# Ordering of the per-step `cols` loads in the recurrent block: the SP load path and the Vector engine's beta stage

A Trainium2 kernel in raw Bass, reviewed for correctness before it was run.

## The reference

~~~python
import numpy as np
import jax
import jax.numpy as jnp
def _softmax(x, axis=-1):
    return jax.nn.softmax(x, axis=axis)
def _gelu(x):
    return jax.nn.gelu(x, approximate=True)
def _silu(x):
    return jax.nn.silu(x)
def _sigmoid(x):
    return jax.nn.sigmoid(x)
def _layernorm(x, axis=-1, eps=1e-05):
    m = jnp.mean(x, axis=axis, keepdims=True)
    v = jnp.var(x, axis=axis, keepdims=True)
    return (x - m) / jnp.sqrt(v + eps)
def _scatter_add(tgt, idx, src, axis=0):
    return tgt.at[idx].add(src)
def _segment_sum(src, seg, n):
    return jax.ops.segment_sum(src, seg, n)
kernel_name = 'mk_recurrent_d1_jaxref_r8_b64d6f'
def setup_inputs(seed: int=0):
    np.random.seed(seed)
    _w = jnp.asarray
    def _L0_attn_setup():
        import jax, jax.numpy as jnp
        import numpy as np
        NV, NK, DK, DV, KC = (32, 16, 128, 128, 4)
        EPS = 1e-06
        def _silu(x):
            return x * jax.nn.sigmoid(x)
        def _l2norm(x):
            return x * jax.lax.rsqrt(jnp.sum(x * x, axis=-1, keepdims=True) + EPS)
        def _gated_delta_rule(q, k, v, g, beta):
            tm = lambda x: jnp.moveaxis(x, 1, 0)
            B, T, H = (q.shape[0], q.shape[1], q.shape[2])
            S0 = jnp.zeros((B, H, q.shape[-1], v.shape[-1]), q.dtype)
            def step(S, xs):
                qt, kt, vt, gt, bt = xs
                S = S * jnp.exp(gt)[..., None, None]
                kS = jnp.einsum('bhk,bhkv->bhv', kt, S)
                S = S + bt[..., None, None] * kt[..., :, None] * (vt - kS)[..., None, :]
                o = jnp.einsum('bhk,bhkv->bhv', qt, S)
                return (S, o)
            _, o = jax.lax.scan(step, S0, (tm(q), tm(k), tm(v), tm(g), tm(beta)))
            return jnp.moveaxis(o, 0, 1)
        key = jax.random.key(seed)
        ks = jax.random.split(key, 10)
        B, T, D = (2, 512, 256)
        key_dim, value_dim = (NK * DK, NV * DV)
        conv_dim = 2 * key_dim + value_dim
        s = 0.02
        return {'hidden_states': jax.random.normal(ks[0], (B, T, D), jnp.float32), 'W_qkv': jax.random.normal(ks[1], (D, conv_dim), jnp.float32) * s, 'W_z': jax.random.normal(ks[2], (D, value_dim), jnp.float32) * s, 'W_b': jax.random.normal(ks[3], (D, NV), jnp.float32) * s, 'W_a': jax.random.normal(ks[4], (D, NV), jnp.float32) * s, 'conv_w': jax.random.normal(ks[5], (conv_dim, KC), jnp.float32) * 0.2, 'dt_bias': jnp.ones((NV,), jnp.float32), 'A_log': jnp.log(jax.random.uniform(ks[6], (NV,), jnp.float32, 0.5, 16.0)), 'norm_w': jnp.ones((DV,), jnp.float32), 'W_out': jax.random.normal(ks[7], (value_dim, D), jnp.float32) * s}
    _L0_attn_in = _L0_attn_setup()
    def _L0_ffn_setup():
        import jax, jax.numpy as jnp
        import numpy as np
        H = 256
        I_MOE = 176
        I_SH = 704
        E = 8
        TOP_K = 2
        B, S = (1, 256)
        def _silu_and_mul(gu, inter):
            return jax.nn.silu(gu[..., :inter]) * gu[..., inter:]
        key = jax.random.key(seed)
        ks = jax.random.split(key, 7)
        sc = 0.02
        return {'hidden_states': jax.random.normal(ks[0], (B, S, H), jnp.float32), 'W_router': jax.random.normal(ks[1], (E, H), jnp.float32) * sc, 'W_sgate': jax.random.normal(ks[2], (1, H), jnp.float32) * sc, 'Ws_gate_up': jax.random.normal(ks[3], (H, 2 * I_SH), jnp.float32) * sc, 'Ws_down': jax.random.normal(ks[4], (I_SH, H), jnp.float32) * sc, 'We_gate_up': jax.random.normal(ks[5], (E, H, 2 * I_MOE), jnp.float32) * sc, 'We_down': jax.random.normal(ks[6], (E, I_MOE, H), jnp.float32) * sc}
    _L0_ffn_in = _L0_ffn_setup()
    _d = {'L0_attn_hidden_states': _L0_attn_in['hidden_states'], 'L0_attn_W_qkv': _L0_attn_in['W_qkv'], 'L0_attn_W_z': _L0_attn_in['W_z'], 'L0_attn_W_b': _L0_attn_in['W_b'], 'L0_attn_W_a': _L0_attn_in['W_a'], 'L0_attn_conv_w': _L0_attn_in['conv_w'], 'L0_attn_dt_bias': _L0_attn_in['dt_bias'], 'L0_attn_A_log': _L0_attn_in['A_log'], 'L0_attn_norm_w': _L0_attn_in['norm_w'], 'L0_attn_W_out': _L0_attn_in['W_out'], 'L0_ffn_W_router': _L0_ffn_in['W_router'], 'L0_ffn_W_sgate': _L0_ffn_in['W_sgate'], 'L0_ffn_Ws_gate_up': _L0_ffn_in['Ws_gate_up'], 'L0_ffn_Ws_down': _L0_ffn_in['Ws_down'], 'L0_ffn_We_gate_up': _L0_ffn_in['We_gate_up'], 'L0_ffn_We_down': _L0_ffn_in['We_down']}
    _x0 = _d['L0_attn_hidden_states']
    _d['L0_attn_hidden_states'] = jax.random.normal(jax.random.fold_in(jax.random.key(seed), 1), (4, 512, 256), dtype=_x0.dtype)
    del _x0
    return _d
def reference(L0_attn_hidden_states, L0_attn_W_qkv, L0_attn_W_z, L0_attn_W_b, L0_attn_W_a, L0_attn_conv_w, L0_attn_dt_bias, L0_attn_A_log, L0_attn_norm_w, L0_attn_W_out, L0_ffn_W_router, L0_ffn_W_sgate, L0_ffn_Ws_gate_up, L0_ffn_Ws_down, L0_ffn_We_gate_up, L0_ffn_We_down):
    def _L0_attn_ref(hidden_states, W_qkv, W_z, W_b, W_a, conv_w, dt_bias, A_log, norm_w, W_out):
        import jax, jax.numpy as jnp
        import numpy as np
        NV, NK, DK, DV, KC = (32, 16, 128, 128, 4)
        EPS = 1e-06
        def _silu(x):
            return x * jax.nn.sigmoid(x)
        def _l2norm(x):
            return x * jax.lax.rsqrt(jnp.sum(x * x, axis=-1, keepdims=True) + EPS)
        def _gated_delta_rule(q, k, v, g, beta):
            tm = lambda x: jnp.moveaxis(x, 1, 0)
            B, T, H = (q.shape[0], q.shape[1], q.shape[2])
            S0 = jnp.zeros((B, H, q.shape[-1], v.shape[-1]), q.dtype)
            def step(S, xs):
                qt, kt, vt, gt, bt = xs
                S = S * jnp.exp(gt)[..., None, None]
                kS = jnp.einsum('bhk,bhkv->bhv', kt, S)
                S = S + bt[..., None, None] * kt[..., :, None] * (vt - kS)[..., None, :]
                o = jnp.einsum('bhk,bhkv->bhv', qt, S)
                return (S, o)
            _, o = jax.lax.scan(step, S0, (tm(q), tm(k), tm(v), tm(g), tm(beta)))
            return jnp.moveaxis(o, 0, 1)
        B, T, D = hidden_states.shape
        key_dim, value_dim = (NK * DK, NV * DV)
        mixed = hidden_states @ W_qkv
        z = (hidden_states @ W_z).reshape(B, T, NV, DV)
        beta = jax.nn.sigmoid(hidden_states @ W_b)
        a = hidden_states @ W_a
        g = -jnp.exp(A_log) * jax.nn.softplus(a + dt_bias)
        xp = jnp.pad(mixed, ((0, 0), (KC - 1, 0), (0, 0)))
        conv = sum((xp[:, i:i + T, :] * conv_w[:, i] for i in range(KC)))
        mixed = _silu(conv)
        q, k, v = jnp.split(mixed, [key_dim, 2 * key_dim], axis=-1)
        q = q.reshape(B, T, NK, DK)
        k = k.reshape(B, T, NK, DK)
        v = v.reshape(B, T, NV, DV)
        rep = NV // NK
        q = jnp.repeat(q, rep, axis=2)
        k = jnp.repeat(k, rep, axis=2)
        q = _l2norm(q) * DK ** (-0.5)
        k = _l2norm(k)
        o = _gated_delta_rule(q, k, v, g, beta)
        var = jnp.mean(o * o, axis=-1, keepdims=True)
        o = o * jax.lax.rsqrt(var + 1e-06) * norm_w * _silu(z)
        return o.reshape(B, T, value_dim) @ W_out
    def _L0_ffn_ref(hidden_states, W_router, W_sgate, Ws_gate_up, Ws_down, We_gate_up, We_down):
        import jax, jax.numpy as jnp
        import numpy as np
        H = 256
        I_MOE = 176
        I_SH = 704
        E = 8
        TOP_K = 2
        B, S = (1, 256)
        def _silu_and_mul(gu, inter):
            return jax.nn.silu(gu[..., :inter]) * gu[..., inter:]
        orig_shape = hidden_states.shape
        x = hidden_states.reshape(-1, H)
        T = x.shape[0]
        logits = x @ W_router.T
        probs = jax.nn.softmax(logits.astype(jnp.float32), axis=-1)
        rw, sel = jax.lax.top_k(probs, TOP_K)
        rw = rw.astype(x.dtype)
        combine = jnp.zeros((T, E), x.dtype).at[jnp.arange(T)[:, None], sel].add(rw)
        sh = _silu_and_mul(x @ Ws_gate_up, I_SH) @ Ws_down
        shared_out = sh * jax.nn.sigmoid(x @ W_sgate.T)
        gu = jnp.einsum('th,ehi->eti', x, We_gate_up)
        h = _silu_and_mul(gu, I_MOE)
        eo = jnp.einsum('eti,eih->eth', h, We_down)
        sparse_out = jnp.einsum('eth,te->th', eo, combine)
        return (shared_out + sparse_out).reshape(orig_shape)
    x = L0_attn_hidden_states
    xn = _layernorm(x, axis=-1)
    s = _L0_attn_ref(xn, L0_attn_W_qkv, L0_attn_W_z, L0_attn_W_b, L0_attn_W_a, L0_attn_conv_w, L0_attn_dt_bias, L0_attn_A_log, L0_attn_norm_w, L0_attn_W_out)
    g = _silu(_L0_ffn_ref(xn, L0_ffn_W_router, L0_ffn_W_sgate, L0_ffn_Ws_gate_up, L0_ffn_Ws_down, L0_ffn_We_gate_up, L0_ffn_We_down))
    x = x + s * g
    return x
_drawn_inputs = setup_inputs
def setup_inputs(seed=0):
    import zlib
    import numpy as np
    out = dict(_drawn_inputs(seed))
    spreads = {'L0_attn_dt_bias': (1.0, 0.6), 'L0_attn_norm_w': (1.0, 0.6)}
    factors = {'L0_attn_W_qkv': 8.0,
     'L0_attn_W_z': 8.0,
     'L0_attn_W_b': 8.0,
     'L0_attn_W_a': 8.0,
     'L0_attn_conv_w': 8.0,
     'L0_attn_A_log': 8.0,
     'L0_attn_W_out': 8.0,
     'L0_ffn_W_router': 8.0,
     'L0_ffn_W_sgate': 8.0,
     'L0_ffn_Ws_gate_up': 8.0,
     'L0_ffn_Ws_down': 8.0,
     'L0_ffn_We_gate_up': 8.0,
     'L0_ffn_We_down': 8.0}
    for name, (base, spread) in spreads.items():
        noise = np.random.default_rng([zlib.crc32(name.encode()), seed]).standard_normal(out[name].shape)
        drawn = base * np.exp(spread * noise) if base else spread * noise
        out[name] = jnp.asarray(drawn.astype(out[name].dtype))
    for name, factor in factors.items():
        out[name] = (out[name] * factor).astype(out[name].dtype)
    return out
~~~

## The kernel before

This version failed with a semaphore race:

~~~text
SemaphoreRace: Pool (I-5525) waits for semaphore $137 cols_in >= 16, which can be met by SP (I-1180) (incremented it to 16) and also by SP (I-1221) (incremented it to 32): on hardware the wait may pass after either.
~~~

Parts that the change does not touch are left out, as marked.

~~~python
from contextlib import ExitStack
import numpy as np
import concourse.bass as bass
from concourse import mybir
F32 = mybir.dt.float32
ALU = mybir.AluOpType
ACT = mybir.ActivationFunctionType
AX = mybir.AxisListType
P = 128
BASE = 4
BATCH, T, D = 4, 512, 256
KT = D // P
NV, NK, KC = 32, 16, 4
REP = NV // NK
C = 128
NC_ = T // C
TILES = BATCH * NC_
U = REP * NC_
STEPS = NK * BATCH
UNITS = STEPS * U
E, I_MOE, I_SH = 8, 176, 704
F = E * I_MOE + I_SH
FT = -(-F // P)
NSMALL = 2 * NV + E + 1
LN_EPS, L2_EPS, RMS_EPS = 1e-5, 1e-6, 1e-6
LOG_DECAY_MIN = -110.0
Q = P // 4
H = P // 2
LEVELS = (2, 4, 8, 16)
NL = len(LEVELS)
BETA, GAM, NGAM, WSUF, GAMC, LOGD = range(6)
KINDS = 6
# ... lines 33 to 41 left out
IDENT, UPTO, AFTER, ONES = (P * k for k in range(4))
IDQ, MERGE1 = 4 * P, 4 * P + Q
MERGE2 = MERGE1 + Q
IOTA = MERGE2 + NL * Q
NCONST = IOTA + E
def prepare_block(nc, x, small_w, decay_rows, keep, comb_rows):
    cst, xnT, prep = keep["cst"], keep["xnT"], keep["prep"]
    with ExitStack() as ctx:
        def sb(name, shape, dt=F32):
            return ctx.enter_context(nc.sbuf_tensor(name, shape, dt))
        def sem(name):
            return ctx.enter_context(nc.semaphore(name))
# ... lines 54 to 81 left out
        ps_t = [ctx.enter_context(nc.psum_tensor(f"ps_t{k}", [P, 512], F32)) for k in range(2)]
        ps_s = [ctx.enter_context(nc.psum_tensor(f"ps_s{k}", [P, 512], F32)) for k in range(2)]
        ps_g = [ctx.enter_context(nc.psum_tensor(f"ps_g{k}", [P, 512], F32)) for k in range(3)]
# ... lines 85 to 266 left out
def ffn_block(nc, wg_dram, wu_dram, wd_dram, keep, comb_rows):
# ... lines 268 to 276 left out
    GROUPS = ((0, 1), (1, 4), (4, 9), (9, FT))
    comb_v = comb_rows.rearrange("(t e) c -> t e c", e=E + 1)
    with ExitStack() as ctx:
        def sb(name, shape, dt=F32):
            return ctx.enter_context(nc.sbuf_tensor(name, shape, dt))
        def sem(name):
            return ctx.enter_context(nc.semaphore(name))
# ... lines 284 to 289 left out
        ps_g = [ctx.enter_context(nc.psum_tensor(f"fps_g{k}", [P, 512], F32)) for k in range(2)]
        ps_u = [ctx.enter_context(nc.psum_tensor(f"fps_u{k}", [P, 512], F32)) for k in range(2)]
        ps_o = [ctx.enter_context(nc.psum_tensor(f"fps_o{k}", [P, 512], F32)) for k in range(2)]
# ... lines 293 to 363 left out
def recurrent_block(nc, x, w_in_dram, w_z_dram, w_out_dram, norm_dram, keep, out):
    cst, xnT, prep, gate = keep["cst"], keep["xnT"], keep["prep"], keep["gate"]
    with ExitStack() as ctx:
        def sb(name, shape, dt=F32):
            return ctx.enter_context(nc.sbuf_tensor(name, shape, dt))
        def sem(name):
            return ctx.enter_context(nc.semaphore(name))
        acc = sb("acc", [P, TILES, D])
        w_in = sb("w_in", [P, KT * 4 * P + 4 * KC])
        w_z = sb("w_z", [P, KT, REP * P])
        w_out = sb("w_out", [P, REP, D])
        w_outn = sb("w_outn", [P, REP, D])
        norm_w = sb("norm_w", [P, 1])
        cols = [sb(f"cols{k}", [P, KINDS * U]) for k in range(BATCH)]
        eps8 = sb("eps8", [P, U])
        mhalf8 = sb("mhalf8", [P, U])
        half4 = sb("half4", [P, NC_])
        scale8 = sb("scale8", [P, U])
        inv128 = sb("inv128", [P, U])
        gmat = sb("gmat", [P, U, C])
        decay = sb("decay", [P, U, C])
        decay_b = sb("decay_b", [P, U, C])
        conv = sb("conv", [P, 4, T])
        mixed = sb("mixed", [P, 2, T])
        q_sq, k_sq = sb("q_sq", [P, NC_]), sb("k_sq", [P, NC_])
        q_t, k_t = sb("q_t", [P, NC_]), sb("k_t", [P, NC_])
        q_rinv, k_norm, k_inv2 = sb("q_rinv", [P, NC_]), sb("k_norm", [P, NC_]), sb("k_inv2", [P, NC_])
        beta_k2 = sb("beta_k2", [P, U])
        wsuf_b = sb("wsuf_b", [P, U])
        q_scale = [sb(f"q_scale{k}", [P, U]) for k in range(2)]
        q_mean2 = [sb(f"q_mean2{k}", [P, U]) for k in range(2)]
        qkT = [sb(f"qkT{k}", [P, 2, T]) for k in range(2)]
        v = [sb(f"v{k}", [P, U, P]) for k in range(2)]
        kw = [sb(f"kw{k}", [P, U, P]) for k in range(2)]
        scores = [sb(f"scores{k}", [P, U, C]) for k in range(2)]
        bmat = sb("bmat", [P, U, C])
        bq = sb("bq", [P, U, Q])
        bq1 = sb("bq1", [P, U, Q])
        bqs = [sb(f"bqs{k}", [P, U, Q]) for k in range(2)]
        xq = sb("xq", [P, U, Q])
        xqT = sb("xqT", [P, U, Q])
        wq = sb("wq", [P, U, Q])
        wh = sb("wh", [P, U, H])
        inv = [sb(f"inv{k}", [P, U, C]) for k in range(2)]
        invT = sb("invT", [P, U, H])
        state = sb("state", [P, REP * P])
        resid = sb("resid", [P, REP * P])
        from_state = sb("from_state", [P, REP * P])
        upd = sb("upd", [P, REP * P])
        o = sb("o", [P, NC_, REP * P])
        o_sq = sb("o_sq", [P, U])
        o_t = sb("o_t", [P, U])
        o_n = sb("o_n", [P, U])
        o_r = sb("o_r", [P, U])
        z = sb("z", [P, NC_, REP * P])
        gated = sb("gated", [P, NC_, REP * P])
        gatedT = sb("gatedT", [P, REP, T])
        ps = [ctx.enter_context(nc.psum_tensor(f"rps{k}", [P, 512], F32)) for k in range(8)]
        TRI, SCAN, OUT = 0, 6, 7
        ORDER = (1, 0, 2, 3)
        PROJ_BANK = (2, 1, 1, 5)
        TOK_BANK = (1, 3, 4, 2)
        KK_BANK, QK_BANK, HALF_BANK = 4, 2, 5
        GT_BANK, OUT_BANK, Z_BANK, D_BANK = (0, 2), (3, 1), (5, 3), (4, 2)
        cols_in, win_in, wz_in, wout_in, norm_in, diag_in, full_in = (
            sem(s) for s in ("cols_in", "win_in", "wz_in", "wout_in", "norm_in", "diag_in", "full_in"))
        init, passed, pe_passed, pool_passed = sem("init"), sem("passed"), sem("pe_passed"), sem("pool_passed")
        proj_ps, q_ps, k_ps, v_ps, kk_ps, qk_ps, d_ps = (
            sem(s) for s in ("proj_ps", "q_ps", "k_ps", "v_ps", "kk_ps", "qk_ps", "d_ps"))
        wq_ps, xq_ps, w32_ps, x32_ps, w64_ps, x64_ps = (
            sem(s) for s in ("wq_ps", "xq_ps", "w32_ps", "x32_ps", "w64_ps", "x64_ps"))
        z_ps, ks_ps, qs_ps, u_ps, s_ps, o_ps, gT_ps, out_ps = (
            sem(s) for s in ("z_ps", "ks_ps", "qs_ps", "u_ps", "s_ps", "o_ps", "gT_ps", "out_ps"))
        decay_done, conv0_done, mixed_done, ksq_done, qsq_done, v_done = (
            sem(s) for s in ("decay_done", "conv0_done", "mixed_done", "ksq_done", "qsq_done", "v_done"))
        wq_done, w32_done, w64_done = (sem(s) for s in ("wq_done", "w32_done", "w64_done"))
        z_done, fs_done, upd_done, osq_done, gT_done, wout_done = (
            sem(s) for s in ("z_done", "fs_done", "upd_done", "osq_done", "gT_done", "wout_done"))
        tap_done, b_done, m_done, kw_done, beta_done = (
            sem(s) for s in ("tap_done", "b_done", "m_done", "kw_done", "beta_done"))
        xq_done, xqT_done, x32_done, x64_done = (sem(s) for s in ("xq_done", "xqT_done", "x32_done", "x64_done"))
        r_done, st_done, o_done, gated_done, acc_done = (sem(s) for s in ("r_done", "st_done", "o_done", "gated_done", "acc_done"))
        g_done, k_pow, q_pow, db_done, x0_done, bqs_done, hide_done, o_pow = (
            sem(s) for s in ("g_done", "k_pow", "q_pow", "db_done", "x0_done", "bqs_done", "hide_done", "o_pow"))
        x_in, stored, final = sem("x_in"), sem("stored"), sem("final")
        XT = NL + 1
        BLOCKS = tuple(slice(k * Q, (k + 1) * Q) for k in range(P // Q))
        conv_flat = conv[:, :, :].rearrange("p a n -> p (a n)")
        x_back = [conv_flat[:, 0:NC_ * D], conv_flat[:, NC_ * D:2 * NC_ * D],
                  mixed[:, :, :].rearrange("p a n -> p (a n)"), gmat[:, :, :].rearrange("p a n -> p (a n)")]
        block = ctx.enter_context(nc.Block())
        def counts(i, b):
            return lambda k: i * (k * BATCH) + k * b + BASE
        @block.sync
        def _(sp):
            sp.dma_start(norm_w[:, :], norm_dram).then_inc(norm_in, 16)
            sp.dma_start(w_in[:, :], w_in_dram[0]).then_inc(win_in, 16)
            sp.dma_start(w_z[:, :, :], w_z_dram[0]).then_inc(wz_in, 16)
            sp.dma_start(w_out[:, :, :], w_out_dram[0]).then_inc(wout_in, 16)
            sp.dma_start(cols[0][:, :], prep[:, 0:1, :]).then_inc(cols_in, 16)
            sp.sem_inc(full_in, BASE)
            with sp.Fori(0, NK) as i:
                for b in range(BATCH):
                    p = b % 2
                    n = counts(i, b)
                    def after(signal, value):
                        sp.wait_ge(signal, sp.snap(value))
                        sp.sem_inc(passed, 1)
                    step = sp.snap(i * BATCH + (b + 1))
                    after(upd_done, n(4))
                    after(st_done, n(5))
                    after(fs_done, n(6))
                    after(kw_done, n(2))
                    sp.dma_start(cols[(b + 1) % BATCH][:, :], prep[:, bass.ds(step, 1), :]).then_inc(cols_in, 16)
                    if b == 0:
                        after(wout_done, i + 1)
                        sp.dma_start(w_out[:, :, :], w_out_dram[bass.ds(i, 1)].rearrange("o p v n -> (o p) v n")).then_inc(wout_in, 16)
                    after(b_done, n(2) + 2)
                    for rows in BLOCKS:
                        sp.dma_start(bq[rows, :, :], bmat[rows, :, rows]).then_inc(diag_in, 16)
                    if b == BATCH - 1:
                        after(proj_ps, n(4) + 4)
                        after(tap_done, n(12) + 12)
                        head = sp.snap(i + 1)
                        sp.dma_start(w_in[:, :], w_in_dram[bass.ds(head, 1)].rearrange("o p n -> (o p) n")).then_inc(win_in, 16)
                    if b == 0:
                        after(z_ps, n(2) + 2)
                        sp.dma_start(w_z[:, :, :], w_z_dram[bass.ds(i, 1)].rearrange("o p k n -> (o p) k n")).then_inc(wz_in, 16)
                    after(xqT_done, n(XT) + XT)
                    for rows in BLOCKS[:2]:
                        sp.dma_start(invT[rows, :, rows], xqT[rows, :, :]).then_inc(full_in, 16)
                    for rows in BLOCKS:
                        sp.dma_start(inv[p][rows, :, rows], xq[rows, :, :]).then_inc(full_in, 16)
            for k, (used, count) in enumerate(((ksq_done, 1), (qsq_done, 1), (v_ps, 2), (d_ps, 2))):
                sp.wait_ge(used, (STEPS + (used is d_ps)) * count + BASE)
                sp.wait_ge(mixed_done, STEPS * 4 + BASE)
                sp.dma_start(x_back[k].rearrange("p (c d) -> p c d", c=NC_),
                             x[k].rearrange("(c p) d -> p c d", p=P)).then_inc(x_in, 16)
            sp.wait_ge(final, BATCH)
            for b in range(BATCH):
                sp.dma_start(out[b].rearrange("(c p) d -> p c d", p=P), acc[:, b * NC_:(b + 1) * NC_, :]).then_inc(stored, 16)
            sp.wait_ge(stored, 16 * BATCH)
        @block.tensor
        def _(pe):
            ident = cst[:, IDENT:IDENT + P]
            def scan_parts(r, n):
                def read_state(c):
                    pe.wait_ge(st_done, n(5) + (2 * c - 1))
                    pe.wait_ge(upd_done, n(4) + c)
                    cs = slice(c * C, (c + 1) * C)
                    nc.tensor.matmul(ps[SCAN][:, 0:REP * P], qkT[r][:, 1, cs], state[:, :], start=True, stop=True).then_inc(ks_ps, 1)
                    pe.wait_ge(fs_done, n(6) + 2 * (c - 1))
                    nc.tensor.matmul(ps[OUT][:, REP * P:2 * REP * P], qkT[r][:, 0, cs], state[:, :], start=True, stop=True).then_inc(qs_ps, 1)
                def solve(c):
                    if c:
                        pe.wait_ge(r_done, n(6) + 2 * c)
                    else:
                        pe.wait_ge(x64_done, n(1) + 1)
                        pe.wait_ge(upd_done, n(4))
                    for g in range(REP):
                        rhs = resid[:, g * P:(g + 1) * P] if c else v[r][:, g * NC_, :]
                        last = nc.tensor.matmul(ps[SCAN][:, g * P:(g + 1) * P], inv[r][:, g * NC_ + c, :], rhs,
                                                start=True, stop=True)
                    last.then_inc(u_ps, 1)
                def attend(c):
                    pe.wait_ge(upd_done, n(4) + c + 1)
                    if c < NC_ - 1:
                        for g in range(REP):
                            last = nc.tensor.matmul(ps[SCAN][:, (REP + g) * P:(REP + g + 1) * P], kw[r][:, g * NC_ + c, :],
                                                    upd[:, g * P:(g + 1) * P], start=True, stop=True)
                        last.then_inc(s_ps, 1)
                    pe.wait_ge(o_done, n(4) + c)
                    pe.wait_ge(hide_done, n(1))
                    for g in range(REP):
                        last = nc.tensor.matmul(ps[OUT][:, g * P:(g + 1) * P], scores[r][:, g * NC_ + c, :],
                                                upd[:, g * P:(g + 1) * P], start=True, stop=True)
                    last.then_inc(o_ps, 1)
                return read_state, solve, attend
            def gated_transpose(n, g):
                pe.wait_ge(gated_done, n(8) + 4 * g + 4)
                if g == 0:
                    pe.wait_ge(x32_done, n(3) + 3)
                for c in range(NC_):
                    last = nc.tensor.transpose(ps[GT_BANK[g]][:, c * C:(c + 1) * C], gated[:, c, g * P:(g + 1) * P], ident)
                last.then_inc(gT_ps, 1)
            def project_out(n, c, loads):
                if c == 0:
                    pe.wait_ge(gT_done, n(2) + 2)
                    pe.wait_ge(wout_done, loads)
                for g in range(REP):
                    last = nc.tensor.matmul(ps[OUT_BANK[c // 2]][:, (c % 2) * D:(c % 2 + 1) * D],
                                            gatedT[:, g, c * C:(c + 1) * C], w_outn[:, g, :],
                                            start=(g == 0), stop=(g == REP - 1))
                if c % 2:
                    last.then_inc(out_ps, 1)
            def project_z(tb, c):
                for m in range(KT):
                    last = nc.tensor.matmul(ps[Z_BANK[c // 2]][:, (c % 2) * D:(c % 2 + 1) * D],
                                            xnT[:, m, tb * T + c * C:tb * T + (c + 1) * C], w_z[:, m, :],
                                            start=(m == 0), stop=(m == KT - 1))
                if c % 2:
                    last.then_inc(z_ps, 1)
            def join_w(n):
                pe.wait_ge(xqT_done, n(XT))
                pe.wait_ge(b_done, n(2))
                pe.sem_inc(pe_passed, 1)
                for u in range(U):
                    for k in (0, 2):
                        last = nc.tensor.matmul(ps[TRI][BLOCKS[k + 1], u * Q:(u + 1) * Q], bmat[BLOCKS[k], u, BLOCKS[k + 1]],
                                                xqT[BLOCKS[k], u, :], start=True, stop=True)
                last.then_inc(w32_ps, 1)
            def join_x(n):
                pe.wait_ge(w32_done, n(1) + 1)
                pe.sem_inc(pe_passed, 1)
                for u in range(U):
                    at = slice((U + u) * Q, (U + u + 1) * Q)
                    nc.tensor.matmul(ps[TRI][BLOCKS[1], at], xq[BLOCKS[1], u, :], wq[BLOCKS[1], u, :], start=True, stop=True)
                    nc.tensor.matmul(ps[TRI][BLOCKS[0], at], wq[BLOCKS[1], u, :], xq[BLOCKS[1], u, :], start=True, stop=True)
                    last = nc.tensor.matmul(ps[TRI][BLOCKS[2], at], wq[BLOCKS[3], u, :], xq[BLOCKS[3], u, :], start=True, stop=True)
# ... lines 583 to 600 left out
            def log_decay(value, g):
                pe.wait_ge(g_done, value)
                nc.tensor.matmul(ps[D_BANK[g]][:, :], cst[:, AFTER:AFTER + P], gmat[:, g * NC_:(g + 1) * NC_, :],
                                 start=True, stop=True).then_inc(d_ps, 1)
# ... lines 605 to 610 left out
            with pe.Fori(0, NK) as i:
                for b in range(BATCH):
# ... lines 613 to 615 left out
                    def project(j):
# ... lines 617 to 619 left out
                        if j == 0:
                            pe.wait_ge(decay_done, n(2) + 2)
                        if j == 2:
                            pe.wait_ge(tap_done, n(12) + 3)
# ... lines 624 to 643 left out
                    def k_products(j):
                        if j:
                            pe.wait_ge(mixed_done, n(4) + 1)
                            pe.wait_ge(decay_done, n(2) + 2)
                        else:
                            pe.wait_ge(mixed_done, n(4) + 2)
# ... lines 650 to 737 left out
            halves_x(n, 1)
            pe.wait_ge(decay_done, n(2) + 2)
            gated_transpose(n, 1)
            pe.wait_ge(x64_done, n(1) + 1)
# ... lines 742 to 763 left out
        def _(act):
# ... lines 765 to 807 left out
            def exp_decay(value, used, g):
                act.wait_ge(d_ps, value)
                act.wait_ge(db_done, used)
                nc.scalar.activation(decay[:, g * NC_:(g + 1) * NC_, :],
                                     ps[D_BANK[g]][:, :].rearrange("p (c t) -> p c t", c=NC_), ACT.Exp).then_inc(decay_done, 1)
            def scale_out_weights(loads):
                act.wait_ge(wout_in, loads * 16)
                nc.scalar.activation(w_outn[:, :, :], w_out[:, :, :], ACT.Copy, scale=norm_w[:, 0:1]).then_inc(wout_done, 1)
            for s in (decay_done, conv0_done, mixed_done, ksq_done, qsq_done, v_done, wq_done, w32_done, w64_done,
                      z_done, fs_done, upd_done, osq_done, gT_done):
                act.sem_inc(s, BASE)
# ... lines 819 to 910 left out
            take_updates, take_state_part, squares = scan_parts(BATCH - 1, n)
            take_join(n)
            take_halves(n)
            take_transposes(n, 0)
            take_transposes(n, 1)
            gate_z(n, 0)
            gate_z(n, 1)
            for c in range(NC_):
                if c:
                    take_state_part(c)
                take_updates(c)
                squares(c)
            for g in range(REP):
                take_transposes(counts(NK, 1), g)
        @block.vector
        def _(dve):
            def col(k, kind, u):
                return cols[k][:, kind * U + u:kind * U + u + 1]
            def chunks(ap):
                return ap.rearrange("p (c t) -> p c t", c=NC_)
            def scan_parts(k, r, n):
                def residual(c):
                    dve.wait_ge(ks_ps, n(3) + c)
                    dve.wait_ge(u_ps, n(4) + c)
                    for g in range(REP):
                        u = g * NC_ + c
                        nc.vector.scalar_tensor_tensor(resid[:, g * P:(g + 1) * P], ps[SCAN][:, g * P:(g + 1) * P],
                                                       col(k, NGAM, u), v[r][:, u, :], ALU.mult, ALU.add).then_inc(r_done, 1)
                def new_state(c):
                    dve.wait_ge(s_ps, n(3) + c + 1)
                    dve.wait_ge(st_done, n(5) + max(2 * c - 1, 0))
                    if c:
                        for g in range(REP):
                            part = slice(g * P, (g + 1) * P)
                            nc.vector.scalar_tensor_tensor(state[:, part], state[:, part], col(k, GAMC, g * NC_ + c),
                                                           ps[SCAN][:, (REP + g) * P:(REP + g + 1) * P],
                                                           ALU.mult, ALU.add).then_inc(st_done, 1)
                    else:
                        nc.vector.tensor_copy(state[:, :], ps[SCAN][:, REP * P:2 * REP * P]).then_inc(st_done, 1)
                def output(c):
                    dve.wait_ge(o_ps, n(4) + c + 1)
                    if c:
                        dve.wait_ge(fs_done, n(6) + 2 * c)
                        nc.vector.tensor_tensor(o[:, c, :], ps[OUT][:, 0:REP * P], from_state[:, :], ALU.add).then_inc(o_done, 1)
                    else:
                        dve.wait_ge(osq_done, n(4))
                        nc.vector.tensor_copy(o[:, c, :], ps[OUT][:, 0:REP * P]).then_inc(o_done, 1)
                return residual, new_state, output
            def gating(n, g):
                dve.wait_ge(o_pow, n(4))
                dve.wait_ge(o_done, n(4))
                dve.wait_ge(z_done, n(2))
                dve.wait_ge(gT_ps, n(2))
                for c in range(NC_):
                    u = g * NC_ + c
                    part = slice(g * P, (g + 1) * P)
                    nc.vector.scalar_tensor_tensor(gated[:, c, part], o[:, c, part], o_r[:, u:u + 1], z[:, c, part],
                                                   ALU.mult, ALU.mult).then_inc(gated_done, 1)
            def add_out(n, tb, h):
                dve.wait_ge(out_ps, n(2) + h + 1)
                at = slice(tb * NC_ + 2 * h, tb * NC_ + 2 * h + 2)
                nc.vector.tensor_tensor(acc[:, at, :], ps[OUT_BANK[h]][:, :].rearrange("p (c d) -> p c d", c=2),
                                        acc[:, at, :], ALU.add).then_inc(acc_done, 1)
            def join(n, r):
                dve.wait_ge(x32_ps, n(1) + 1)
                for rows, dst in ((BLOCKS[1], invT[BLOCKS[1], :, 0:Q]), (BLOCKS[2], inv[r][BLOCKS[2], :, BLOCKS[3]]),
                                  (BLOCKS[0], inv[r][BLOCKS[0], :, BLOCKS[1]])):
                    nc.vector.tensor_copy(dst, ps[TRI][rows, U * Q:2 * U * Q].rearrange("p (u t) -> p u t", u=U)).then_inc(x32_done, 1)
            def halves(n, r):
                dve.wait_ge(x64_ps, n(1) + 1)
                nc.vector.tensor_copy(inv[r][0:H, :, H:P], ps[HALF_BANK][0:H, :].rearrange("p (u t) -> p u t", u=U)).then_inc(x64_done, 1)
            for s in (tap_done, b_done, m_done, kw_done, beta_done, xq_done, xqT_done, x32_done, x64_done,
                      r_done, st_done, o_done, gated_done, acc_done):
                dve.sem_inc(s, BASE)
            for t in (qkT[1], v[1], kw[1], scores[1], inv[0], inv[1], invT, bmat, xq, xqT, o):
                nc.vector.memset(t[:, :, :], 0.0)
            nc.vector.memset(ps[TRI][:, :], 0.0)
            for t in (o_r, q_scale[1], q_mean2[1]):
                nc.vector.memset(t[:, :], 0.0)
            nc.vector.memset(eps8[:, :], L2_EPS)
            nc.vector.memset(mhalf8[:, :], -0.5)
            nc.vector.memset(half4[:, :], 0.5)
            nc.vector.memset(inv128[:, :], 1.0 / (P * P))
            nc.vector.memset(scale8[:, :], float(P) ** -0.5).then_inc(init, 1)
            nc.vector.memset(cols[BATCH - 1][:, :], 0.0).then_inc(init, 1)
            dve.wait_ge(init, 5)
            with dve.Fori(0, NK) as i:
                for b in range(BATCH):
                    p, r = b % 2, 1 - b % 2
                    n = counts(i, b)
                    residual, new_state, output = scan_parts((b - 1) % BATCH, r, n)
                    def taps(j):
                        for t in range(KC - 1):
                            shift = KC - 1 - t
                            k = 4 * KT * P + j * KC + t
                            if t == 0:
                                dve.wait_ge(conv0_done, n(4) + ORDER.index(j) + 1)
                            else:
                                dve.wait_ge(tap_done, n(12) + 3 * ORDER.index(j) + t)
                            nc.vector.scalar_tensor_tensor(conv[:, j, shift:T], ps[PROJ_BANK[j]][:, 0:T - shift], w_in[:, k:k + 1],
                                                           conv[:, j, shift:T], ALU.mult, ALU.add).then_inc(tap_done, 1)
                    def by_head(row):
                        return row.rearrange("p (g c) -> p g c", g=REP)
                    def k_beta():
                        dve.wait_ge(ksq_done, n(1) + 1)
                        dve.wait_ge(cols_in, i * (16 * BATCH) + 16 * (b + 1))
                        dve.wait_ge(k_pow, n(2))
                        dve.wait_ge(db_done, n(2))
                        nc.vector.tensor_scalar(k_t[:, :], k_sq[:, :], L2_EPS, None, ALU.add).then_inc(beta_done, 1)
                        dve.wait_ge(beta_done, n(4) + 1)
                        nc.vector.reciprocal(k_inv2[:, :], k_t[:, :]).then_inc(beta_done, 1)
                        dve.wait_ge(beta_done, n(4) + 2)
                        nc.vector.tensor_tensor(by_head(beta_k2[:, :]), by_head(cols[b][:, BETA * U:(BETA + 1) * U]),
                                                k_inv2[:, :].unsqueeze(1).to_broadcast([P, REP, NC_]), ALU.mult).then_inc(beta_done, 1)
                        dve.wait_ge(beta_done, n(4) + 3)
                        nc.vector.tensor_tensor(wsuf_b[:, :], beta_k2[:, :], cols[b][:, WSUF * U:(WSUF + 1) * U],
                                                ALU.mult).then_inc(beta_done, 1)
                    def b_of_head(g):
                        us = slice(g * NC_, (g + 1) * NC_)
                        dve.wait_ge(kk_ps, n(1) + 1)
                        dve.wait_ge(db_done, n(2) + g + 1)
                        dve.wait_ge(w64_ps, n(1) + 1)
                        nc.vector.tensor_tensor(bmat[:, us, :], chunks(ps[KK_BANK][:, :]), decay_b[:, us, :], ALU.mult).then_inc(b_done, 1)
                    def scores_of_head(g):
                        us = slice(g * NC_, (g + 1) * NC_)
                        dve.wait_ge(qk_ps, n(1) + 1)
                        nc.vector.tensor_tensor(scores[p][:, us, :], chunks(ps[QK_BANK][:, :]), decay_b[:, us, :], ALU.mult).then_inc(m_done, 1)
                    def decayed_k(g):
                        us = slice(g * NC_, (g + 1) * NC_)
                        dve.wait_ge(k_ps, n(1) + 1)
                        dve.wait_ge(beta_done, n(4) + 4)
                        nc.vector.tensor_tensor(kw[p][:, us, :], chunks(ps[TOK_BANK[1]][:, :]),
                                                wsuf_b[:, us].unsqueeze(2).to_broadcast([P, NC_, P]), ALU.mult).then_inc(kw_done, 1)
                    def first_transpose():
                        dve.wait_ge(x0_done, n(2) + 2)
                        nc.vector.transpose(xqT[:, :, :], xq[:, :, :]).then_inc(xqT_done, 1)
                    def merge(lv):
                        dve.wait_ge(xq_ps, n(NL) + lv + 1)
                        nc.vector.tensor_tensor(xq[:, :, :], ps[TRI][:, U * Q:2 * U * Q].rearrange("p (u t) -> p u t", u=U),
                                                xq[:, :, :], ALU.add).then_inc(xq_done, 1)
                        dve.wait_ge(xq_done, n(NL) + lv + 1)
                        nc.vector.transpose(xqT[:, :, :], xq[:, :, :]).then_inc(xqT_done, 1)
                    taps(1)
                    join(n, r)
                    taps(0)
                    gating(n, 0)
                    taps(2)
                    k_beta()
                    halves(n, r)
                    gating(n, 1)
                    decayed_k(0)
                    decayed_k(1)
                    b_of_head(0)
                    b_of_head(1)
                    taps(3)
                    scores_of_head(0)
                    scores_of_head(1)
                    new_state(0)
                    output(0)
                    residual(1)
                    add_out(n, (b - 2) % BATCH, 0)
                    first_transpose()
                    new_state(1)
                    output(1)
                    merge(0)
                    residual(2)
                    new_state(2)
                    merge(1)
                    output(2)
                    add_out(n, (b - 2) % BATCH, 1)
                    residual(3)
                    merge(2)
                    output(3)
                    merge(3)
            n = counts(NK, 0)
            residual, new_state, output = scan_parts(BATCH - 1, 1, n)
            join(n, 1)
            for g in range(REP):
                gating(n, g)
            halves(n, 1)
            for c in range(NC_):
                if c:
                    residual(c)
                if c < NC_ - 1:
                    new_state(c)
                output(c)
            add_out(n, BATCH - 2, 0)
            add_out(n, BATCH - 2, 1)
            n = counts(NK, 1)
            for g in range(REP):
                gating(n, g)
            add_out(n, BATCH - 1, 0)
            add_out(n, BATCH - 1, 1)
            dve.wait_ge(acc_done, n(2) + 2)
            for b in range(BATCH):
                at = slice(b * NC_, (b + 1) * NC_)
                nc.vector.tensor_tensor(acc[:, at, :], acc[:, at, :], gate[:, at, :], ALU.mult).then_inc(acc_done, 1)
            dve.wait_ge(x_in, 16 * BATCH)
            dve.wait_ge(acc_done, n(2) + 2 + BATCH)
            for b in range(BATCH):
                row = acc[:, b * NC_:(b + 1) * NC_, :].rearrange("p c d -> p (c d)")
                nc.vector.tensor_tensor(row, row, x_back[b], ALU.add).then_inc(final, 1)
        @block.gpsimd
        def _(pool):
            def output_norms(n, r):
                pool.wait_ge(osq_done, n(4) + 4)
                pool.wait_ge(gated_done, n(8) + 8)
                nc.gpsimd.tensor_tensor(o_t[:, :], o_sq[:, :], q_mean2[r][:, :], ALU.mult).then_inc(o_pow, 1)
                pool.wait_ge(o_pow, n(4) + 1)
                nc.gpsimd.tensor_tensor(o_t[:, :], o_t[:, :], eps8[:, :], ALU.add).then_inc(o_pow, 1)
                pool.wait_ge(o_pow, n(4) + 2)
# ... lines 1122 to 1124 left out
            def log_decays(k, loads, used):
                pool.wait_ge(cols_in, loads)
                pool.wait_ge(d_ps, used)
                pool.sem_inc(pool_passed, 1)
                nc.gpsimd.affine_select(gmat[:, :, :], cols[k][:, LOGD * U:(LOGD + 1) * U].unsqueeze(2).to_broadcast([P, U, C]),
                                        [[0, U], [1, C]], ALU.is_ge, 0.0, base=0, channel_multiplier=-1).then_inc(g_done, 1)
            for s in (g_done, k_pow, q_pow, db_done, x0_done, bqs_done, hide_done, o_pow):
                pool.sem_inc(s, BASE)
            for t in (z, acc):
# ... lines 1134 to 1137 left out
            with pool.Fori(0, NK) as i:
                for b in range(BATCH):
# ... lines 1140 to 1145 left out
                    def decays_by_beta(g):
                        us = slice(g * NC_, (g + 1) * NC_)
                        pool.wait_ge(beta_done, n(4) + 3)
                        pool.wait_ge(decay_done, n(2) + g + 1)
                        pool.wait_ge(m_done, n(2))
                        nc.gpsimd.tensor_tensor(decay_b[:, us, :], decay[:, us, :],
# ... lines 1152 to 1202 left out
_INS = ["x", "small_w", "decay_rows", "consts", "ffn_gate", "ffn_up", "ffn_down", "w_in", "w_z", "w_out", "norm_w"]
def program(nc, a, out):
    with ExitStack() as ctx:
        def sb(name, shape):
            return ctx.enter_context(nc.sbuf_tensor(name, shape, F32))
# ... lines 1208 to 1214 left out
        comb_rows = nc.dram_tensor("comb_rows", [TILES * (E + 1), P], F32).ap()
# ... lines 1216 to 1218 left out
def kernel(**inputs):
# ... lines 1220 to 1255 left out
    for name in _INS:
        arr = np.ascontiguousarray(data[name])
        arrays[f"in_{name}"] = arr
        aps[name] = nc.dram_tensor(f"in_{name}", arr.shape, mybir.dt.from_np(arr.dtype), kind="ExternalInput").ap()
    out = nc.dram_tensor("out", [BATCH, T, D], F32, kind="ExternalOutput").ap()
# ... lines 1261 to 1264 left out
~~~

## The change

The load of the next step's decay and beta columns should not be issued until the Pool engine has taken the current step's columns, so that each `cols_in` value stands for exactly one finished transfer. SP therefore waits on `g_done`, which the Pool raises after reading the columns, before it issues the next `cols` transfer. The Vector engine no longer waits on `cols_in`. It relies on `decay_done`, which is downstream of the same load through Pool, PE and ACT.

~~~diff
--- before.py
+++ after.py
@@ -473,8 +473,9 @@
                     after(upd_done, n(4))
                     after(st_done, n(5))
                     after(fs_done, n(6))
                     after(kw_done, n(2))
+                    after(g_done, n(1) + 1)
                     sp.dma_start(cols[(b + 1) % BATCH][:, :], prep[:, bass.ds(step, 1), :]).then_inc(cols_in, 16)
                     if b == 0:
                         after(wout_done, i + 1)
                         sp.dma_start(w_out[:, :, :], w_out_dram[bass.ds(i, 1)].rearrange("o p v n -> (o p) v n")).then_inc(wout_in, 16)
@@ -1012,9 +1013,9 @@
                     def by_head(row):
                         return row.rearrange("p (g c) -> p g c", g=REP)
                     def k_beta():
                         dve.wait_ge(ksq_done, n(1) + 1)
-                        dve.wait_ge(cols_in, i * (16 * BATCH) + 16 * (b + 1))
+                        dve.wait_ge(decay_done, n(2) + 2)
                         dve.wait_ge(k_pow, n(2))
                         dve.wait_ge(db_done, n(2))
                         nc.vector.tensor_scalar(k_t[:, :], k_sq[:, :], L2_EPS, None, ALU.add).then_inc(beta_done, 1)
                         dve.wait_ge(beta_done, n(4) + 1)
~~~

## The check

The check is the build for the chip, then a run in the instruction-level simulator with its race detector on. The run must end, and the outputs must be finite and agree with the reference within bounds. The ways it can end:

A. it passes
B. a data race: two accesses to the same memory (SBUF, PSUM or DRAM) that nothing orders, a PSUM bank conflict among them
C. a semaphore race: a wait that different increments can meet, or an increment or clear that is not ordered with a wait and can change what the wait sees
D. deadlock or hang: instructions wait on each other for ever, whether the build finds the cycle, the simulator stops, or the run times out
E. NaN or inf turns up in an output or on the way
F. wrong values: finite, but they differ from the reference by more than the check allows
G. a read of memory that was never written or still holds another tile's data, or an access out of bounds
H. the build refuses the kernel: no space, an operand or instruction that the hardware rules do not allow, or a check of the builder such as low-precision accumulation
I. the chip stops the program with an error

## The review, before the run

**`cols_in`, the reported semaphore.** SP issues one load before the loop and one per step. Number steps s = 4i + b. The load for step s brings the count to 16(s+1).

The only remaining waiter in view is Pool, at `pool.wait_ge(cols_in, loads)` in `log_decays`. That wait is followed by the `affine_select`, which raises `g_done`. The shown counts imply one `log_decays` before the loop and one per step for the step after:
- SP's final wait on `d_ps` is `(STEPS + 1) * 2 + BASE`.
- The PE epilogue waits `decay_done >= n(2) + 2` with `counts(NK, 0)`.

So `g_done` is BASE+1 once step 0's columns are read, and BASE+s+1 once step s's are. At step s the new `after(g_done, n(1) + 1)` asks for exactly s+BASE+1. The load for step s+1 is therefore issued only after Pool saw 16(s+1), meaning all 16 increments of load s had landed. Two loads are never in flight on this semaphore. The initial pair (16 and 32) is covered at s=0 with BASE+1.

**`g_done` itself.** Its next increment needs `cols_in >= 16(s+2)`, which needs the load behind SP's wait. Only one increment can first meet that wait. PE's wait is protected because `log_decays` waits on `d_ps` before rewriting `gmat`.

**Vector engine.** `k_beta` reads `cols[b]` for BETA and WSUF. The new order runs: load s, Pool wait, `g_done`, PE `log_decay`, `d_ps`, ACT `exp_decay`, `decay_done >= n(2)+2`, DVE. Every link is a semaphore on the producing instruction.

The next `decay_done` increment belongs to step s+1. Since `decay` is single-buffered, its `act.wait_ge(db_done, used)` has to cover step s's `decays_by_beta`, which waits `beta_done >= n(4)+3`, after this DVE wait. In the old version the DVE wait on `cols_in` had the same weakness as Pool's at step 0, where `kw_done >= n(2)` covers nothing yet. Removing it is right.

**Deadlock.** SP at step s needs Pool's work from iteration s-1. That work needs the load SP issued in step s-1 and the earlier `d_ps`. Nothing there needs an SP transfer of step s.

For DVE, `taps(0)` needs `conv0_done` for j=0. That needs `project(0)`, which already waits `decay_done >= n(2)+2`. `k_beta` follows `taps(0)`, so its new wait adds no edge.

**Reuse of `cols`.** At step s the slot (s+1)%4 last held step s-3. Its scan readers ran in step s-2. `upd_done >= n(4)`, `st_done >= n(5)` and `fs_done >= n(6)` cover all scans through step s-1. `kw_done` and `g_done` cover the beta and Pool reads.

**Other DMA semaphores.**
- `win_in` is reloaded after `proj_ps >= n(4)+4` and `tap_done >= n(12)+12`.
- `wout_in` is reloaded after `wout_done >= i+1`. `wout_done` is not in the BASE list, so i+1 is the right number.
- `wz_in` is reloaded after `z_ps >= n(2)+2`.
- `diag_in` and `full_in` batches are separated by the next step's `b_done` and `xqT_done` chains.

**Counts.** `st_done` rises 1+2+2=5 per step, `r_done` 6, `gated_done` 8. The Vector engine's `acc_done` wait before the `gate` products is BASE+132, against 128 loop additions plus 4 in the epilogue.

**Bounds, numerics, build.** The last trip reads `prep` at index 64 and `w_in_dram` at index 16. Both need one padded entry, in code not shown and unchanged. `LOG_DECAY_MIN = -110` keeps the exponent finite. The change adds no buffer or PSUM use, only one wait and one counter increment per SP step.

**Least trusted place.** The left-out `log_decays` call sites: without one call before the loop, `n(1) + 1` would hang at step 0. The shown totals support that call. The earlier run stopped near the start of this block, so later orderings outside view may still hold a fault.

Chances: A 0.64, B 0.09, C 0.10, D 0.06, E 0.02, F 0.05, G 0.02, H 0.01, I 0.01.

Forecast: A

## The result

The version failed with a data race.

~~~text
PsumBankConflict: PSUM bank conflict (core 0): PE WRITE(rps7) and the earlier DVE READ(rps7) both use PSUM bank 7, partitions 0-31, and nothing orders them: the earlier instruction is DVE instruction #320 and engine PE is only synchronized with DVE instructions through #319. Two engines may not access one 2048-byte PSUM bank within the same 32-partition quadrant at the same time, reads included and whether or not their bytes overlap (here partitions 0-127 on DVE and 0-127 on PE): the bank is one single-ported RAM per partition and the hardware does not arbitrate. On trn2 the NEFF runs to completion and NRT reports TRAINIUM_NC_ERROR_TYPE_PSUM_COLLISION (NRT_EXEC_COMPLETED_WITH_ERR, code 1004), a colliding read can return corrupted data and a colliding Activation or DVE write is mostly dropped; measured for every pairing of a PE write, an Activation read or write and a DVE read or write in one block, clean across quadrants and across banks. Order the two with a semaphore wait, or put them on different banks. (neuron-cc's scheduler fences such pairs, in a pass concourse does not run; Tile serializes the accesses to each PSUM bank.)
Prior Instruction I-4813 : DVE TensorCopy wait:S[osq_done]>=R[DVE_tmp_4719] out=[dt.float32@o_set:[[1024, 128], [1, 256]]] in=[dt.float32@rps7_set:[[512, 128], [1, 256]]]  update:S[o_done]++1
Current Instruction I-1652 :  PE Matmult wait:S[fs_done]>=R[PE_tmp_1649] out=[dt.float32@rps7_set+256:[[512, 128], [1, 256]]] in=[dt.float32@state_set:[[256, 128], [1, 256]], dt.float32@qkT1_set+128:[[1024, 128], [1, 128]]] start_tensor_calc=True stop_tensor_calc=True tile_size=(128, 128) tile_position=(0, 0)  update:S[qs_ps]++1
~~~

## The repair

A later version passed the same check. Against the failing version:

~~~diff
--- before.py
+++ after.py
@@ -507,40 +507,43 @@
         @block.tensor
         def _(pe):
             ident = cst[:, IDENT:IDENT + P]
             def scan_parts(r, n):
                 def read_state(c):
                     pe.wait_ge(st_done, n(5) + (2 * c - 1))
                     pe.wait_ge(upd_done, n(4) + c)
                     cs = slice(c * C, (c + 1) * C)
                     nc.tensor.matmul(ps[SCAN][:, 0:REP * P], qkT[r][:, 1, cs], state[:, :], start=True, stop=True).then_inc(ks_ps, 1)
-                    pe.wait_ge(fs_done, n(6) + 2 * (c - 1))
+                    pe.wait_ge(o_done, n(4) + c)
                     nc.tensor.matmul(ps[OUT][:, REP * P:2 * REP * P], qkT[r][:, 0, cs], state[:, :], start=True, stop=True).then_inc(qs_ps, 1)
                 def solve(c):
                     if c:
                         pe.wait_ge(r_done, n(6) + 2 * c)
                     else:
                         pe.wait_ge(x64_done, n(1) + 1)
                         pe.wait_ge(upd_done, n(4))
+                        pe.wait_ge(st_done, n(5))
                     for g in range(REP):
                         rhs = resid[:, g * P:(g + 1) * P] if c else v[r][:, g * NC_, :]
                         last = nc.tensor.matmul(ps[SCAN][:, g * P:(g + 1) * P], inv[r][:, g * NC_ + c, :], rhs,
                                                 start=True, stop=True)
                     last.then_inc(u_ps, 1)
                 def attend(c):
                     pe.wait_ge(upd_done, n(4) + c + 1)
                     if c < NC_ - 1:
                         for g in range(REP):
                             last = nc.tensor.matmul(ps[SCAN][:, (REP + g) * P:(REP + g + 1) * P], kw[r][:, g * NC_ + c, :],
                                                     upd[:, g * P:(g + 1) * P], start=True, stop=True)
                         last.then_inc(s_ps, 1)
                     pe.wait_ge(o_done, n(4) + c)
                     pe.wait_ge(hide_done, n(1))
+                    if c:
+                        pe.wait_ge(fs_done, n(6) + 2 * c)
                     for g in range(REP):
                         last = nc.tensor.matmul(ps[OUT][:, g * P:(g + 1) * P], scores[r][:, g * NC_ + c, :],
                                                 upd[:, g * P:(g + 1) * P], start=True, stop=True)
                     last.then_inc(o_ps, 1)
                 return read_state, solve, attend
             def gated_transpose(n, g):
                 pe.wait_ge(gated_done, n(8) + 4 * g + 4)
                 if g == 0:
                     pe.wait_ge(x32_done, n(3) + 3)
~~~

## Which parts matter

Each of these was run through the same check:

- only the part of the repair at lines 516 to 516 (from `pe.wait_ge(fs_done, n(6) + 2 * (c - 1))`) of the failing version: passed the check
- only the part of the repair at lines 524 to 524 (from `for g in range(REP):`) of the failing version: failed with a data race, as before
- only the part of the repair at lines 538 to 538 (from `for g in range(REP):`) of the failing version: failed with a data race, as before

## Why

**The fault.** PSUM bank 7 is `ps[OUT]` (`TRI, SCAN, OUT = 0, 6, 7`), and it holds two separate results. `attend(c)` writes columns 0 to 255, which the Vector engine's `output(c)` reads. `read_state(c)` writes columns 256 to 511. The columns are disjoint, but the bank and all four quadrants are the same, so the accesses still have to be ordered.

The tool's two instructions can be identified from their operands:
- The DVE `TensorCopy` waits on `osq_done` and reads 256 columns of `rps7` into the start of `o`. This is the `else` branch of `output`, so c = 0.
- The PE matmul reads `qkT1_set+128`, which is `qkT[r][:, 0, cs]` with `cs` starting at 128, so c = 1. It writes `rps7_set+256` and raises `qs_ps`, so it is the second matmul of `read_state(1)`.

With s = 4i + b, `n(k)` is k·s + BASE. Before its second matmul, `read_state(1)` waits for three values:
- `st_done >= n(5) + 1`. This is exactly the increment of `new_state(0)`.
- `upd_done >= n(4) + 1`. `attend(0)` already waits for that value, and it does not involve `output(0)`.
- `fs_done >= n(6) + 0`. This value was reached in the previous step, or is the starting count at step 0.

The Vector engine runs `new_state(0)` and then `output(0)`. The signal PE waits for thus comes from the instruction just before the copy. That fits "only synchronized with DVE instructions through #319" with the copy as #320.

`new_state(0)` itself waits for `s_ps`, which `attend(0)` raises before its writes to `ps[OUT]`, and for `st_done >= n(5)`, which was met before this step's scan. The wait `pe.wait_ge(o_done, n(4) + c)` in `attend(1)` comes too late. `attend(1)` needs `upd_done` n(4)+2, behind `solve(1)`, `residual(1)` and that residual's `ks_ps` from `read_state(1)`.

The waits of `read_state` leave the same gap at c = 2 and c = 3, unless left-out PE code closes it. There `st_done` reaches n(5)+3 and n(5)+5 in `new_state(1)` and `new_state(2)`, each ahead of `output(1)` and `output(2)`.

**The change under review.** It touched none of these lines. The racing lines are the same in the earlier version, whose report was the `cols_in` race. The reading that this race was already there and had not yet been reported is an inference.

**The repair.** The line `pe.wait_ge(o_done, n(4) + c)` in `read_state` removes the fault, and alone it passed. `output(c-1)` raises `o_done` to n(4)+c, so PE now waits for the read itself.

It also keeps what the old `fs_done` wait gave. For c ≥ 2, `output(c-1)` has waited for `fs_done >= n(6) + 2 * (c - 1)`. For c = 1 after step 0, the previous step's `output(3)` waited for the value that is now n(6), and it precedes `output(0)` on the same engine. This is a cure: the Vector engine's read of the bank now finishes before the write.

The `st_done` wait in `solve(0)` and the `fs_done` wait in `attend` have nothing to do with this failure. Each alone failed with a data race, as before, and the check passes without either. For `solve(0)` the reason is visible: PE's earlier `solve(3)` waited for `residual(3)`, which follows `new_state(2)` on the Vector engine. For `attend`, the ACT epilogue runs `take_state_part(c)` before `take_updates(c)`. That would make the wait redundant, but the bodies and the loop order are left out.

**Not settled.** The evidence does not show whether the two accesses overlap in time on a chip.

## On a chip

Yes, if the two overlap in time: the Trainium skill's "PSUM — Partial Sum Buffer" page says that a TensorE write and a VectorE access to one bank and quadrant, disjoint columns included, raise `PSUM_COLLISION` with status 1004, and that the colliding read mostly returns wrong data. Overlap is plausible, because `output(0)` directly follows the instruction that releases PE, but no chip run is shown.

## The review in hindsight

The review closed the reported `cols_in` race correctly and found no fault in the changed lines. It missed the race because it never examined the PSUM banks. Its remark on PSUM is "The change adds no buffer or PSUM use, only one wait and one counter increment per SP step." That is true of the change. What is missing is a check of the unchanged code's banks, although the earlier version had stopped at a semaphore race and had never shown its PSUM ordering to be clean.

The review did say that "later orderings outside view may still hold a fault". The faulty ordering was in view: `read_state`, `attend`, `new_state`, `output` and the Vector engine's loop order are all printed, though the order of the calls on PE is left out.

Listing the users of `ps[OUT]` would have shown it. `output(c)` reads the lower half and `read_state(c+1)` writes the upper half, so PE needs `o_done >= n(4) + c + 1` before that write. The waits there are on `st_done`, `upd_done` and `fs_done`. The review even counted "`st_done` rises 1+2+2=5 per step". Placing the first of those five beside `new_state(0)` and then `output(0)` would have shown that PE is released one Vector instruction too early.

## What to carry to other kernels

When two results share a PSUM bank in different columns, list every access to the bank and find what orders each pair from different engines that touches the same 32-partition quadrant, reads against reads included. Disjoint columns do not help, as the bank conflict here shows. A semaphore raised by one instruction says nothing of the next instruction on the same engine, so check that the awaited increment shows the access that must be finished to be complete, for example because it belongs to that access, to a later compute instruction of that engine, or to an instruction whose engine had itself waited for one of these. When a version only repairs an earlier report, review the unchanged code too, because the earlier run did not show it to be clean.
